# A change to a kernel

A Trainium2 kernel in raw Bass. Each change is traced through the code before it is run; then its result is given, and at the end why.

## The inputs

From the reference program:

~~~python
kernel_name = 'mk_adaln_d1_jaxref_r4_5d569c'
~~~

The reference program's inputs, by name, type and shape:

~~~text
L0_attn_x: float32 [4, 2048, 256]
L0_attn_head_dim_mask: int32 [128]
L0_attn_w_q: float32 [256, 128]
L0_attn_w_k: float32 [256, 128]
L0_attn_w_v: float32 [256, 128]
L0_attn_w_o: float32 [128, 256]
L0_ffn_shared_gate: float32 [512, 256]
L0_ffn_shared_up: float32 [512, 256]
L0_ffn_shared_down: float32 [256, 512]
L0_ffn_gate_w: float32 [8, 256, 512]
L0_ffn_up_w: float32 [8, 256, 512]
L0_ffn_down_w: float32 [8, 512, 256]
L0_ffn_router_w: float32 [8, 256]
L0_ffn_routing_bias: float32 [8]
L0_c: float32 [4, 256]
L0_wmod: float32 [256, 1536]
~~~

## The kernel

This version passes the check below. Parts that the changes do not touch are left out, as marked.

~~~python
from contextlib import ExitStack
import numpy as np
import concourse.bass as bass
from concourse import mybir
F32 = mybir.dt.float32
F32R = mybir.dt.float32r
BF16 = mybir.dt.bfloat16
I32 = mybir.dt.int32
U32 = mybir.dt.uint32
ALU = mybir.AluOpType
ACT = mybir.ActivationFunctionType
AX_X = mybir.AxisListType.X
P = 128
# ... lines 14 to 16 left out
def product(pe, out, l_hi, l_lo, r_hi, r_lo, first=True, last=True):
# ... lines 18 to 23 left out
def attention_phase(nc, d, x, cT_in, wmod, wqkv, wo, mask, router_w, router_bias):
    NB, S, H = x.shape
    D = P
    HC = H // P
    NT = S // P
    GQ = 256
    NG = S // GQ
    ALL = NB * NG
    SCALE = float(D) ** -0.5
    PAIR = 1024
    HALF = NT // 2
    RING = 3 * HALF
    QS = NG + 1
    with ExitStack() as ctx:
        sb = lambda n, s, t: ctx.enter_context(nc.sbuf_tensor(n, s, t))
        sem = lambda n: ctx.enter_context(nc.semaphore(n))
        s_pair = [ctx.enter_context(nc.psum_tensor(f"s_pair{i}", [P, PAIR], F32)) for i in range(2)]
        t_pair = ctx.enter_context(nc.psum_tensor("t_pair", [P, PAIR], F32))
        o_bank = ctx.enter_context(nc.psum_tensor("o_bank", [P, 512], F32))
        y_bank = ctx.enter_context(nc.psum_tensor("y_bank", [P, 512], F32))
        rows, ident = d.mod_rows, d.ident
        W = d.piece
        region = lambda n, s, t, o: nc.alloc_sbuf_tensor_at(n, s, t, offset=o)
        at = lambda k: d.z_at + 4 * S * k
        kT_hi, kT_lo = ([region(f"{n}{a}", [P, S], F32R, at(4 * a + k)) for a in range(2)]
                        for k, n in enumerate(("kT_hi", "kT_lo")))
        v_hi, v_lo = ([region(f"{n}{a}", [P, NT, D], F32R, at(4 * a + k + 2)) for a in range(2)]
                      for k, n in enumerate(("v_hi", "v_lo")))
        at = lambda k: d.w_shared_at + 4 * k
        XS = region("XS", [P, 3, 2, H], F32, at(0))
        w_hi, w_lo = (region(n, [P, HC, 3 * D], F32R, at(6 * H + 3 * D * HC * k)) for k, n in enumerate(("w_hi", "w_lo")))
        o = 6 * H + 6 * D * HC
        hT_hi, hT_lo = (region(n, [P, HC, GQ], F32R, at(o + HC * GQ * k)) for k, n in enumerate(("hT_hi", "hT_lo")))
# ... lines 57 to 90 stand in the diff
        negmax = sb("negmax", [P, 2], F32)
# ... lines 92 to 98 stand in the diff
        w_loaded, wo_loaded = sem("w_loaded"), sem("wo_loaded")
        x_in = [sem(f"x_in{i}") for i in range(3)]
# ... lines 101 to 103 left out
        mod_mm, mod_fix, row_fix, rows_moved = sem("mod_mm"), sem("mod_fix"), sem("row_fix"), sem("rows_moved")
        row_copied = sem("row_copied")
        wo_split = sem("wo_split")
# ... lines 107 to 111 left out
        s_mm, max_done, exp_done = sem("s_mm"), sem("max_done"), sem("exp_done")
# ... lines 113 to 115 left out
        y_mm, x1_done = sem("y_mm"), sem("x1_done")
# ... lines 117 to 142 left out
        def ring(G, k):
# ... lines 144 to 221 left out
            def normalise(m):
                pool.wait_ge(rstd_done, 2 * m + 2)
                for t in range(2):
                    pool.tensor_scalar(XS[:, m % 3, t, :], XS[:, m % 3, t, :], mv[:, m % 3, t, 0:1],
                                       rstd[:, m % 3, t:t + 1], ALU.subtract, ALU.mult).then_inc(xhat_done, 1)
# ... lines 227 to 291 left out
        def _(act):
# ... lines 293 to 342 left out
            def exps(G, c, h):
                t = 2 * G + c
                act.wait_ge(max_done, 4 * t + 4)
                act.activation(prob[:, c, PAIR * h:PAIR * h + PAIR], s_pair[h][:], ACT.Exp,
                               bias=negmax[:, c:c + 1], accum_out=esum[:, G % 2, c, h:h + 1]).then_inc(exp_done, 1)
            def high(G, c, h, i, n):
                act.wait_ge(t_mm, turned_at(G, c, h, i + n - 1))
                r = ring(G, HALF * h + 4 * i)
                act.activation(pT_hi[:, r:r + 4 * n, P * c:P * c + P],
                               t_pair[:, 512 * i:512 * (i + n)].rearrange("p (k q) -> p k q", q=P),
                               ACT.Copy).then_inc(t_hi, 1)
            def output_high(G):
                act.wait_ge(o_mm, G + 1)
                act.activation(oT_hi[:], o_bank[:, 0:GQ], ACT.Copy).then_inc(oT_hi_done, 1)
            def modulation_row(n):
                act.wait_ge(mod_mm, n + 2)
                act.activation(row_buf[:, n, :], o_bank[0:NB, :], ACT.Copy).then_inc(row_copied, 1)
            act.wait_ge(mod_mm, 1)
            act.wait_ge(w_split, 4)
            for G in range(ALL):
                m = G + NG
# ... lines 364 to 369 stand in the diff
                    modulation_row(0)
                if has_m(m):
# ... lines 372 to 387 left out
                    output_high(G - 1)
                high(G, 1, 0, 0, 1)
# ... lines 390 to 397 stand in the diff
                if m > NG:
                    pe.wait_ge(vq_lo_done, 2 * m)
                elif m >= 2:
                    pe.wait_ge(vt_done, 2 * m - 2)
                for t in range(2):
                    pe.wait_ge(xhat_done, 2 * m + t + 1)
                    for c in range(HC):
                        mm = pe.transpose(x_home(m)[:, GQ * c + P * t:GQ * c + P * t + P],
                                          XS[:, m % 3, t, P * c:P * c + P], ident[:])
                mm.then_inc(x_mm, 1)
            def project_rows(out, which, m):
                hi, lo = h_of(m)
                for c in range(HC):
                    mm = product(pe, out, w_hi[:, c, which * D:which * D + D], w_lo[:, c, which * D:which * D + D],
# ... lines 412 to 425 left out
            def turn_values(m):
                pe.wait_ge(v_copied, m - NG + 1)
                pe.wait_ge(vq_lo_done, 2 * m + 1)
                for t in range(2):
                    mm = pe.transpose(vq_home(m)[:, P * t:P * t + P], vt[:, m % 2, P * t:P * t + P], ident[:])
# ... lines 431 to 445 left out
            for w in range(2):
                for hc in range(HC):
                    for k in range(HC):
                        o = w * H + hc * P
                        mm = pe.matmul(o_bank[:, (w * HC + hc) * NB:(w * HC + hc + 1) * NB],
# ... lines 451 to 487 left out
            def turn(G, c, h):
                pe.wait_ge(exp_done, 4 * G + 2 * c + h + 1)
                for i in range(2):
                    if h == 1:
                        pe.wait_ge(t_lo, split_at(G, c, 0, i))
                    elif i == 0 and (G or c):
                        pe.wait_ge(t_lo, 6 * G + 3 * c)
                    for k in range(4):
                        o = PAIR * h + 512 * i + P * k
                        mm = pe.transpose(t_pair[:, 512 * i + P * k:512 * i + P * k + P], prob[:, c, o:o + P], ident[:])
                    mm.then_inc(t_mm, 1)
            def values(G, h):
# ... lines 500 to 507 left out
                for k in range(HALF * h, HALF * h + HALF):
                    mm = product(pe, o_bank[:, 0:GQ], v_hi[b % 2][:, k, :], v_lo[b % 2][:, k, :],
# ... lines 510 to 512 left out
            def project(G):
# ... lines 514 to 520 left out
                for c in range(2):
                    mm = product(pe, y_bank[:, H * c:H * c + H], oT_hi[:, P * c:P * c + P],
# ... lines 523 to 527 left out
            for G in range(ALL):
# ... lines 529 to 547 left out
                turn(G, 1, 0)
                if G + 1 < ALL:
                    scores(G + 1, 0, 0)
                if G >= 1:
                    project(G - 1)
# ... lines 553 to 562 stand in the diff
            def statistics(m):
                dve.wait_ge(x_in[m % 3], 16 * (m // 3 + 1))
# ... lines 565 to 569 left out
            def normalise(m):
                dve.wait_ge(rstd_done, 2 * m + 2)
                for t in range(2):
                    dve.tensor_scalar(XS[:, m % 3, t, :], XS[:, m % 3, t, :], mv[:, m % 3, t, 0:1],
                                      rstd[:, m % 3, t:t + 1], ALU.subtract, ALU.mult).then_inc(xhat_done, 1)
            def rows_low(m):
                dve.wait_ge(hT_hi_done, m + 1)
                hi, lo = h_of(m)
                dve.tensor_tensor(lo, vt[:, m % 2, :].rearrange("p (c q) -> p c q", c=HC), hi.bitcast(F32),
                                  ALU.subtract).then_inc(hT_lo_done, 1)
            def keys_low(m):
                dve.wait_ge(k_hi_done, m + 1)
                hi, lo = k_of(m)
                dve.tensor_tensor(lo, k_home(m), hi.bitcast(F32), ALU.subtract).then_inc(k_lo_done, 1)
# ... lines 584 to 658 left out
            def output_low(G):
                dve.wait_ge(oT_hi_done, G + 1)
                dve.tensor_tensor(oT_lo[:], o_bank[:, 0:GQ], oT_hi[:].bitcast(F32), ALU.subtract).then_inc(oT_lo_done, 1)
            def residual(G):
# ... lines 663 to 665 left out
                for c in range(2):
                    tile = XR[:, G % 3, c, :]
                    dve.scalar_tensor_tensor(out=tile, in0=y_bank[:, H * c:H * c + H],
                                             scalar=rden[:, G % 2, c:c + 1], in1=tile,
                                             op0=ALU.mult, op1=ALU.add).then_inc(x1_done, 1)
            def residual_statistics(G):
                for c in range(2):
                    dve.wait_ge(x1_done, 2 * G + c + 1)
                    dve.bn_stats(d.stats1[:, 2 * G + c, :], XR[:, G % 3, c, :]).then_inc(d.stats1_done, 1)
# ... lines 675 to 678 left out
            for G in range(ALL):
                m = G + NG
                if G == 4:
                    dve.wait_ge(d.router_split, 1)
                    dve.tensor_tensor(d.rw_both[:, :, d.E:2 * d.E], d.rw_raw[:], d.rw_both[:, :, 0:d.E].bitcast(F32),
                                      ALU.subtract).then_inc(d.router_split, 1)
# ... lines 685 to 688 left out
                    residual_statistics(G - 2)
                for b in range(NB - 1):
# ... lines 691 to 696 stand in the diff
                low(G, 0, 0, 1, 1)
                first_max(G, 1)
# ... lines 699 to 703 left out
                    values_low(m)
                if has_m(m + 3):
# ... lines 706 to 711 stand in the diff
                    first_max(G + 1, 0)
                if G >= 1:
# ... lines 714 to 724 stand in the diff
    pass
def inside(n, count):
    return not isinstance(n, int) or 0 <= n < count
def gated_blocks(ctx, nc, d, tag, count, H, I):
    HC, IC = H // P, I // P
    HALF_IC = IC // 2
    f = Namespace()
    sb = lambda n, s, t: ctx.enter_context(nc.sbuf_tensor(f"{tag}_{n}", s, t))
    sem = lambda n: ctx.enter_context(nc.semaphore(f"{tag}_{n}"))
# ... lines 734 to 753 stand in the diff
        return (aT_hi[:, at, :], aT_lo[:, at, :]) if at < 3 else (f.fourth[0][:], f.fourth[1][:])
    def up_home(k):
        return (u_bank, a_bank)[k % 2]
    def pe_turn_rows(pe, m, columns, rows, ready, value, free=None, taken=0):
# ... lines 758 to 760 left out
        elif inside(m - 1, count):
            pe.wait_ge(f.xT_lo_done, m)
        for c in range(columns):
            mm = pe.transpose(x_bank[:, P * c:P * c + P], rows(c), d.ident[:])
        mm.then_inc(f.xT_mm, 1)
    def pe_turn_two(pe, m, rows, ready, value):
        pe.wait_ge(ready, value)
        pe.wait_ge(f.xT_lo_done, m)
        for c in range(HC):
            for t in range(2):
                o = P * (2 * c + t)
                mm = pe.transpose(x_bank[:, o:o + P], rows(c, t), d.ident[:])
        mm.then_inc(f.xT_mm, 2)
    def pe_pair_gate_up(pe, m, k, weights, up_free, value, beside=iter(())):
# ... lines 775 to 777 left out
        flat = lambda t, c: t[:, k // 2 % 2, c, :, :].rearrange("p t n -> p (t n)")
        for out, hi, lo, done in ((g_bank, *weights[0], f.gate_mm), (up_home(k), *weights[1], f.up_mm)):
            if done is f.up_mm and inside(value - 1, count):
                pe.wait_ge(up_free, value)
            for i in range(HALF_IC):
                o = P * (HALF_IC * (k % 2) + i)
                for c in range(HC):
                    x_hi, x_lo = flat(xT_hi, c), flat(xT_lo, c)
                    w_hi, w_lo = hi(c)[:, o:o + P], lo(c)[:, o:o + P]
                    for n, (w, x) in enumerate(((w_hi, x_hi), (w_hi, x_lo), (w_lo, x_hi))):
                        mm = pe.matmul(out[:, 2 * P * i:2 * P * i + 2 * P], w, x, start=(c == 0 and n == 0),
                                       stop=(c == HC - 1 and n == 2))
                        if i == HALF_IC - 1 and c == HC - 1 and n == 2:
                            mm.then_inc(done, 1)
# ... lines 792 to 794 left out
    def pe_pair_down(pe, t, homes, weights, parts=(0, 1)):
        hi, lo = weights[2]
        for half in parts:
            a_hi, a_lo = aT_home(homes[half])
            for i in range(HALF_IC):
                c = HALF_IC * half + i
                o = 2 * P * i + P * t
                mm = product(pe, f.y_bank[t][:, 0:H], a_hi[:, o:o + P], a_lo[:, o:o + P],
                             hi(c), lo(c), c == 0, c == IC - 1)
# ... lines 804 to 812 stand in the diff
    def act_pair_products_high(act, m, at):
        act.wait_ge(f.prod_done, m + 1)
        act.activation(aT_home(at)[0], prod[:], ACT.Copy).then_inc(f.aT_hi_done, 1)
    def act_silu(act, m):
# ... lines 817 to 825 stand in the diff
                          ALU.subtract).then_inc(f.xT_lo_done, 2)
    def dve_pair_products_low(dve, m, at):
        dve.wait_ge(f.aT_hi_done, m + 1)
        dve.tensor_tensor(aT_home(at)[1], prod[:], aT_home(at)[0].bitcast(F32),
                          ALU.subtract).then_inc(f.aT_lo_done, 1)
    def dve_products(dve, m, up):
# ... lines 832 to 835 left out
        dve.tensor_tensor(prod[:], silu_g[:], up[:, 0:I], ALU.mult).then_inc(f.prod_done, 1)
# ... lines 837 to 839 left out
    f.act_both_high, f.act_two_high, f.act_silu = act_both_high, act_two_high, act_silu
    f.act_pair_products_high = act_pair_products_high
# ... lines 842 to 847 stand in the diff
    second = lambda k: d.stats1[:, tb, 3 * k + 2]
    gap, both, squares = d.mean_gap[:, tb], d.mean_sum[:, tb], d.squares[:, tb]
    dve.tensor_tensor(gap, mean(0), mean(1), ALU.subtract).then_inc(d.moments, 1)
    dve.tensor_tensor(both, mean(0), mean(1), ALU.add).then_inc(d.moments, 1)
    dve.tensor_tensor(squares, second(0), second(1), ALU.add).then_inc(d.moments, 1)
    dve.wait_ge(d.moments, 5 * b + 3)
    dve.scalar_tensor_tensor(out=gap, in0=gap, scalar=(d.row - 4) / 4.0, in1=gap,
                             op0=ALU.mult, op1=ALU.mult).then_inc(d.moments, 1)
    dve.wait_ge(d.moments, 5 * b + 4)
    dve.tensor_tensor(squares, squares, gap, ALU.add).then_inc(d.moments, 1)
def deviations(pool, d, b):
# ... lines 859 to 863 left out
    pool.tensor_tensor(d.rstd[:, tb], d.mean_gap[:, tb], d.minus_half[:], ALU.pow).then_inc(d.rstd_done, 1)
def offsets(dve, d, first, last):
    tb = slice(d.TB * first, d.TB * last + d.TB)
    dve.wait_ge(d.rstd_done, 2 * last + 2)
    dve.scalar_tensor_tensor(out=d.offset[:, tb], in0=d.mean_sum[:, tb], scalar=-0.5, in1=d.rstd[:, tb],
                             op0=ALU.mult, op1=ALU.mult).then_inc(d.offset_done, 1)
def keep_busy(pe, d, out, n):
    for _ in range(n):
        pe.matmul(out[:, 0:4 * P].rearrange("p (k n) -> p k n", k=4), d.before[:],
                  d.ones[:].unsqueeze(1).to_broadcast([P, 4, P]), start=True, stop=True)
def columns_of(parts, lo_at, o, n):
    return lambda c: parts[:, o + n * c:o + n * c + n], lambda c: parts[:, lo_at + o + n * c:lo_at + o + n * c + n]
def ffn_phase(nc, d, out):
    E, I, W, ROW = d.E, d.I, d.piece, d.row
    H = ROW - 4
    HC, IC = H // P, I // P
    NB, NT, TB = d.NB, d.NT, d.TB
    T = P * NT
    STEPS = d.steps
    ALL = STEPS + d.extra
# ... lines 884 to 887 left out
    GROUPS = len(d.groups)
    GS = STEPS // GROUPS
    RING = d.ring
# ... lines 891 to 896 left out
    for i in range(LATE):
# ... lines 898 to 903 left out
        first = len(chunk_order)
# ... lines 905 to 909 left out
    PIECE = I
    PIECES = 4 * W // PIECE
    Z, rows = d.Z, d.mod_rows
    with ExitStack() as ctx:
        sb = lambda n, s, t: ctx.enter_context(nc.sbuf_tensor(n, s, t))
        sem = lambda n: ctx.enter_context(nc.semaphore(n))
        f = gated_blocks(ctx, nc, d, "f", L0 + LATE, H, I)
        w_hi_done, w_lo_done = sem("w_hi_done"), sem("w_lo_done")
        x_bank, l_bank, r_bank = f.bank[3], f.bank[6], f.bank[7]
        rw_both, bias = d.rw_both, d.bias_col
        rw_hi = rw_both[:, :, 0:E]
        spare = d.spare
# ... lines 922 to 930 stand in the diff
        f.fourth = [nc.alloc_sbuf_tensor_at(n, [P, I], F32R, offset=more_at + 4 * (2 * H + I * k))
                    for k, n in enumerate(("aT_hi3", "aT_lo3"))]
        o = 2 * H + 2 * I
        late_norm = of_two(more[:, o:o + 2 * H])
        assert o + 2 * H <= SLOT
        h = more[:, SLOT:SLOT + 4 * ROW].rearrange("p (s t h) -> p s t h", s=2, t=2)
        o = SLOT + 4 * ROW
        y, late_vt = (of_two(more[:, o + 2 * H * k:o + 2 * H * k + 2 * H]) for k in range(2))
        assert o + 4 * H <= 2 * SLOT
        rstd, offset = d.rstd, d.offset
# ... lines 941 to 950 left out
        slot = rest
        best1, code1, best2, code2, total, gap, place2 = (
            sb(n, [P, GS, 2], F32) for n in ("best1", "code1", "best2", "code2", "total", "gap", "place2"))
        base = sb("base", [P, GROUPS + 1, E], F32)
# ... lines 955 to 962 left out
        behind = h_rows[PLAN_GROUP % RING].rearrange("p s t h -> p (s t h)")[:, 0:B * E].rearrange(
# ... lines 964 to 967 left out
        expert_of = sb("expert_of", [1, B + 1], F32)
        packed = sb("packed", [1, PACKS], F32)
# ... lines 970 to 976 stand in the diff
        logit_done, prob_done = sem("logit_done"), sem("prob_done")
        route, rank_mm, placed = sem("route"), sem("rank_mm"), sem("placed")
        sent = [sem(f"sent{i}") for i in range(RING)]
# ... lines 980 to 997 left out
        def at(j):
# ... lines 999 to 1007 left out
        def experts(eng, j):
            at_pack = at(j // 2 if isinstance(j, int) else half(j, 0))
            packed = eng.value_load(d.table[0:1, 1, at_pack], min_val=0, max_val=E ** 4 - 1)
            return [(packed >> (LOG_E * k)) & (E - 1) for k in range(4)]
        def raw_half(e, n):
            parts = d.w_all[:, ds(e & 1, 1) if not isinstance(e, int) else slice(e, e + 1), 0:2 * W].bitcast(F32)
            return parts.rearrange("p o (a n) -> p (o a) n", n=I)[:, :, I // 2 * n:I // 2 * n + I // 2]
        def of_half(t, n):
# ... lines 1016 to 1026 stand in the diff
            return STEPS + s if s < d.extra else L0 + s - d.extra
        def single_norm(s):
# ... lines 1029 to 1036 left out
        def _(sp):
            sp.dma_start(rows[:, :, 0:H], d.mod_d.rearrange("o (b n) -> o b n", b=NB)[:, :, 3 * H:4 * H]
                         .to_broadcast([P, NB, H])).then_inc(gate_loaded, 16)
            for j in range(2):
                for k in range(HC):
                    src = d.mod_d.rearrange("o (b j c p) -> p (o j) c b", b=NB, j=4, c=HC)[:, j + 1, k, :]
                    sp.dma_start(d.mod_cols[:, j, k, :], src, allow_slow_non_contiguous=True).then_inc(gate_loaded, 16)
# ... lines 1044 to 1051 left out
            def load_weights(e, k, n):
                o = n * k
                part, at_w = (o // W) % 2, o % W
# ... lines 1055 to 1059 left out
            for e in range(E):
                row = sp.value_load(free_i[0:1, e:e + 1], min_val=0, max_val=d.all_rows - 2 * P)
# ... lines 1062 to 1101 left out
        def _(pool):
# ... lines 1103 to 1118 left out
            def load(j, par):
                row = pool.value_load(d.table[0:1, 0, at(j)], min_val=0, max_val=d.all_rows - 2 * P)
# ... lines 1121 to 1146 left out
        def _(act):
            def normalise(m):
                if m % TB == 0:
                    act.wait_ge(offset_done, m // TB + 1)
                    for k in (m // TB, m // TB + NB // 2):
                        act.wait_ge(x_loaded[k], 16)
# ... lines 1153 to 1162 stand in the diff
                n = STEPS + s
                act.activation(single_norm(s), Z[:, d.home(n), :], ACT.Identity, scale=rstd[:, n:n + 1],
                               bias=offset[:, n:n + 1]).then_inc(single_done, 1)
            def single_high(s):
                m = step_of(s)
                b = (STEPS + s) // TB
                act.wait_ge(f.xT_mm, m + 1)
                if s == 0:
                    act.wait_ge(gate_loaded, 80)
                if s >= 2:
                    act.wait_ge(f.xT_lo_done, step_of(s - 2) + 1)
                for c in range(HC):
                    act.activation(single_vt(s)[:, P * c:P * c + P], x_bank[:, P * c:P * c + P], ACT.Identity,
                                   scale=d.mod_cols[:, 1, c, b:b + 1], bias=d.mod_cols[:, 0, c, b:b + 1]
                                   ).then_inc(vt_done, 1)
                act.wait_ge(vt_done, HC * s + HC)
                act.activation(f.pair_rows(f.xT_hi, m), single_vt(s).rearrange("p (c t) -> p c t", t=P),
                               ACT.Copy).then_inc(f.xT_hi_done, 1)
            def split_high(j, n, e):
                if isinstance(e, int):
                    act.wait_ge(sent[1], ONCE * (GROUPS // RING))
                    act.wait_ge(d.w_ready, 64)
                else:
# ... lines 1186 to 1196 stand in the diff
                elif n + 3 < ALL:
                    normalise_single(n + 3 - STEPS)
                if n >= 1:
                    f.act_pair_products_high(act, n - 1, home(n - 1))
                if n + 2 < STEPS:
                    act.wait_ge(logit_mm, n // 2 + 1)
                    f.act_both_high(act, n + 2, n + 2)
# ... lines 1204 to 1210 left out
                if n < STEPS and n % 2 == 0:
# ... lines 1212 to 1214 left out
                    act.activation(logits_T[:], l_bank[0:2 * E, :], ACT.Identity, bias=bias[:]).then_inc(logit_copied, 1)
# ... lines 1216 to 1267 left out
        def _(pe):
            def router(n):
                def small(part, c, low):
# ... lines 1271 to 1275 left out
                    mm = pe.matmul(l_bank[0:2 * E, o:o + 2 * P], rw_both[:, c, :], x, start=(c == 0), stop=(c == HC - 1))
# ... lines 1277 to 1281 left out
            def turn_logits(n):
                pe.wait_ge(logit_copied, n // 2 + 1)
                for i in range(2):
                    for part in range(2):
                        o = 2 * P * part + P * i
                        k = 2 * E * (2 * i + part)
                        mm = pe.transpose(l_bank[:, k:k + 2 * E], logits_T[:, o:o + P], d.ident[0:2 * E, 0:2 * E])
                mm.then_inc(logit_turned, 1)
            def ranks(g):
# ... lines 1291 to 1294 left out
                pe.matmul(r_bank[:, 0:wide], d.before[:], picks, start=True, stop=False)
                for s in range(1, 2 * size):
                    pe.matmul(r_bank[:, E * s:wide], d.ones[:], picks[:, 0:wide - E * s], start=False,
                              stop=s == 2 * size - 1)
                for t in range(2 * size):
                    mm = pe.matmul(r_bank[:, wide:wide + E], d.ones[:], picks[:, E * t:E * t + E],
                                   start=(t == 0), stop=(t == 2 * size - 1))
# ... lines 1302 to 1308 stand in the diff
                    s = tile_of(m) - STEPS
                    after_single = s not in (0, d.extra)
                    f.pe_turn_rows(pe, m, HC, lambda c: single_norm(s)[:, P * c:P * c + P], single_done, s + 1,
                                   vt_done if after_single else None, HC * s)
# ... lines 1313 to 1330 left out
            def down_pair(m):
                pe.wait_ge(f.aT_lo_done, m + 2)
# ... lines 1333 to 1346 stand in the diff
                if n % 2 and n >= 3:
                    down_pair(n - 3)
                if n % GS == 1 and 1 <= n // GS <= GROUPS:
                    ranks(n // GS - 1)
                routed = n < STEPS and n % 2 == 0
# ... lines 1352 to 1357 stand in the diff
            whole = lambda parts, g: lambda c: parts[:, HC * g + c, :]
            current = [(whole(d.w_cur_hi, g), whole(d.w_cur_lo, g)) for g in range(2)]
# ... lines 1360 to 1388 left out
            for k in range(2):
                pe.wait_ge(f.aT_lo_done, last + k + 1)
                for t in range(2):
                    if k == 0:
                        bank_free(last + t)
                    f.pe_pair_down(pe, t, (home(last), home(last + 1)), shared_weights, (k,))
# ... lines 1395 to 1407 stand in the diff
                dve.tensor_tensor(f.pair_rows(f.xT_lo, m), single_vt(s).rearrange("p (c t) -> p c t", t=P),
                                  f.pair_rows(f.xT_hi, m).bitcast(F32), ALU.subtract).then_inc(f.xT_lo_done, 1)
            def add_logits(n):
                dve.wait_ge(logit_turned, n // 2 + 1)
                parts = l_bank[:, 0:8 * E].rearrange("p (q k e) -> p q e k", k=2, e=E)
                pair = logits[:, n % GS:n % GS + 2, :, :].rearrange("p t s e -> p (t s) e")
                dve.tensor_reduce(pair, parts, AX_X, ALU.add).then_inc(logit_done, 1)
            def gated(m):
# ... lines 1416 to 1418 left out
                dve.tensor_tensor(gys[m >= L0][:, m % 2, :], f.y_bank[m % 2][:, 0:H], rows[:, tile_of(m) // TB, 0:H],
                                  ALU.mult).then_inc(f.y_out, 1)
            def shared_out(m):
                dve.wait_ge(f.y_out, shared_count(m))
                z = Z[:, d.home(tile_of(m)), :]
                dve.tensor_tensor(z, gys[m >= L0][:, m % 2, :], z, ALU.add).then_inc(gy_done, 1)
# ... lines 1425 to 1456 left out
            def scores(g):
                first, size = d.groups[g]
# ... lines 1459 to 1546 left out
            def split_low(j, n, e):
                dve.wait_ge(w_hi_done, 2 * j + n + 1)
                dve.tensor_tensor(of_half(d.w_cur_lo, n), raw_half(e, n), of_half(d.w_cur_hi, n).bitcast(F32),
                                  ALU.subtract).then_inc(w_lo_done, 1)
            def gate_chunk(k):
# ... lines 1552 to 1556 left out
                dve.tensor_tensor(slots[:, k % SLOTS], slots[:, k % SLOTS], gate, ALU.mult).then_inc(gated_done, 1)
            def output_chunk(k):
# ... lines 1559 to 1562 left out
                dve.tensor_tensor(own, own, slots[:, k % SLOTS], ALU.add).then_inc(out_done, 1)
            def add_late(i):
                k = chunk_order.index((ALL + i) // C)
                m = L0 + i
                dve.wait_ge(f.y_mm, m + 1)
                dve.wait_ge(y_sum[k % SLOTS], 16 * (k // SLOTS + 1))
# ... lines 1569 to 1582 stand in the diff
                    offsets(dve, d, NB - 1, NB - 1)
                if n + 3 < STEPS:
                    scale(n + 3)
                if n >= 3:
                    gated(n - 3)
                if n + 3 < STEPS:
                    shift(n + 3)
# ... lines 1590 to 1620 left out
            def step(j, par):
                if par == 0:
                    who[:] = experts(dve, j)
                first = isinstance(j, int) and j == 0
# ... lines 1625 to 1676 left out
    d.ident = sb("ident", [P, P], F32)
    d.minus_half = sb("minus_half", [P, 16], F32)
    d.before = sb("before", [P, P], BF16)
# ... lines 1680 to 1704 left out
        H = d.row - 4
# ... lines 1706 to 1719 left out
def layer(nc, x, mask, cT_in, wmod, wqkv, wo, shared_gate, shared_up, shared_down, router_w, router_bias,
          gate_w, up_w, down_w, out):
    d = Namespace()
    NB, S, H = x.shape
# ... lines 1724 to 1726 left out
    d.NB, d.NT, d.E = NB, T // P, E
# ... lines 1728 to 1733 left out
    I = shared_gate.shape[2]
    d.piece = H * I // P
    d.row = H + 4
    d.TB = S // P
    d.early = NB // 2
    d.steps = T // P // 2
    d.extra = 10
    d.ring = 4
    chunk = 4
    d.groups = [(n, chunk) for n in range(0, d.steps, chunk)]
# ... lines 1744 to 1752 left out
    with ExitStack() as ctx:
        sb = lambda n, s, t: ctx.enter_context(nc.sbuf_tensor(n, s, t))
        sem = lambda n: ctx.enter_context(nc.semaphore(n))
        d.mod_rows = sb("mod_rows", [P, NB, 3 * H], F32)
        d.stats1 = sb("stats1", [P, T // P, 6], F32)
        d.mean_gap, d.mean_sum, d.squares, d.rstd, d.offset = (
            sb(n, [P, T // P], F32) for n in ("mean_gap", "mean_sum", "squares", "rstd1", "offset1"))
# ... lines 1760 to 1766 left out
        d.x_loaded = [sem(f"x_loaded{b}") for b in range(NB)]
# ... lines 1768 to 1770 left out
        d.router_loaded, d.router_split, d.offset_done = sem("router_loaded"), sem("router_split"), sem("offset_done")
# ... lines 1772 to 1776 left out
        d.Z = nc.alloc_sbuf_tensor_at("Z", [P, T // P, H], F32, offset=d.z_at)
        d.w_shared = nc.alloc_sbuf_tensor_at("w_shared", [P, 6 * d.piece], F32R, offset=d.w_shared_at)
        d.first_half = (0, NB // 2)
        batches = [b + NB // 2 * k for b in range(NB // 2) for k in range(2)]
        d.home = lambda n: d.TB * batches.index(n // d.TB) + n % d.TB
        def load_rows(sp, b):
            t = d.home(d.TB * b)
# ... lines 1784 to 1798 stand in the diff
        d.pad = sb("pad", [P, d.row], F32)
        d.block_rows = sb("block_rows", [P, d.pairs, 2], F32)
        d.table = sb("table", [1, 2, d.blocks], I32)
        d.ends_i = sb("ends_i", [1, E], I32)
        d.I = I
        ffn_phase(nc, d, out.rearrange("b (p t) h -> b p t h", p=P))
def kernel(**inputs):
# ... lines 1806 to 1809 left out
    H = a["wmod"].shape[0]
    E, _, I = a["ffn_gate_w"].shape
# ... lines 1812 to 1838 left out
~~~

## The check

Each version is built for the chip and then run in the instruction-level simulator with its race detector on. The run must end, and the outputs must be finite and agree with the reference within bounds. A version can fail by a data race, a semaphore race, a deadlock, NaN or inf, wrong values, a read of memory that it has not written, or a refusal by the build. The simulator fills memory that was never written with NaN and refuses most reads of bytes that still belong to an earlier tile.

## Change 1, to the kernel above

~~~diff
--- before.py
+++ after.py
@@ -57,34 +57,31 @@
         vt = region("vt", [P, 2, 512], F32, at(o + 2 * HC * GQ))
         piece_hi = region("piece_hi", [P, W], F32R, at(o + 2 * HC * GQ + 1024))
         assert o + 2 * HC * GQ + 1024 + W <= 6 * W
-        XR = sb("XR", [P, 3, 2, H], F32)
+        prob = sb("prob", [P, 2, S], F32)
+        flat = prob[:, :, :].rearrange("p a s -> p (a s)")
+        assert nc.sbuf_base == d.h0_at
         wo_masked = sb("wo_masked", [P, H], F32)
         wo_gated = sb("wo_gated", [P, H], F32)
+        sign = sb("sign", [NB, H], F32)
+        piece_raw = sb("piece_raw", [P, W], F32)
         wo_hi = sb("wo_hi", [P, 2, H], F32R)
+        assert nc.sbuf_base >= d.h0_at + 8 * (d.steps // len(d.groups)) * d.row
+        XR = sb("XR", [P, 3, 2, H], F32)
         wo_lo = sb("wo_lo", [P, 2, H], F32R)
         mask_i = sb("mask_i", [P, 1], I32)
         mask_f = sb("mask_f", [P, 1], F32)
         cT = sb("cT", [P, HC, NB], F32)
         ce = sb("ce", [P, HC, NB], F32)
-        sign = sb("sign", [NB, H], F32)
         mod_cols = sb("mod_cols", [P, 2, HC, NB], F32)
         stats = sb("stats", [P, 3, 2, 6], F32)
         mv = sb("mv", [P, 3, 2, 2], F32)
         veps = sb("veps", [P, 3, 2], F32)
         rstd = sb("rstd", [P, 3, 2], F32)
-        qT_hi = sb("qT_hi", [P, QS, GQ], F32R)
-        qT_lo = sb("qT_lo", [P, QS, GQ], F32R)
-        prob = sb("prob", [P, 2, S], F32)
-        flat = prob[:, :, :].rearrange("p a s -> p (a s)")
         wmod_rows = region("wmod_rows", [P, 2, HC, 512], F32, d.z_at + 4 * S * 5)
         wmod_sb = flat[:, 0:HC * 6 * H].rearrange("p (k n) -> p k n", k=HC)
         w_raw = flat[:, HC * 6 * H:HC * (6 * H + 3 * D)].rearrange("p (k n) -> p k n", k=HC)
         wo_raw = flat[:, HC * (6 * H + 3 * D):HC * (6 * H + 3 * D) + H]
         row_buf = XR[0:NB, :, :, :].rearrange("p a t h -> p (a t h)")[:, 0:4 * H].rearrange("p (k n) -> p k n", k=2)
-        pT_hi = sb("pT_hi", [P, RING, GQ], F32R)
-        pT_lo = sb("pT_lo", [P, RING, GQ], F32R)
-        early_hi = pT_hi[:, 0:NT, :].rearrange("p (m c) q -> p m c q", c=HC)
-        early_lo = pT_lo[:, 0:NT, :].rearrange("p (m c) q -> p m c q", c=HC)
         oT_hi = sb("oT_hi", [P, GQ], F32R)
         oT_lo = sb("oT_lo", [P, GQ], F32R)
         bmax = sb("bmax", [P, 2, 3], F32)
@@ -92,7 +89,14 @@
         esum = sb("esum", [P, 2, 2, 2], F32)
         den = sb("den", [P, 2, 2], F32)
         rden = sb("rden", [P, 2, 2], F32)
-        piece_raw = sb("piece_raw", [P, W], F32)
+        pT_hi = sb("pT_hi", [P, RING, GQ], F32R)
+        pT_lo = sb("pT_lo", [P, RING, GQ], F32R)
+        early_hi = pT_hi[:, 0:NT, :].rearrange("p (m c) q -> p m c q", c=HC)
+        early_lo = pT_lo[:, 0:NT, :].rearrange("p (m c) q -> p m c q", c=HC)
+        assert nc.sbuf_base <= d.xT_at
+        qT_hi = sb("qT_hi", [P, QS, GQ], F32R)
+        qT_lo = sb("qT_lo", [P, QS, GQ], F32R)
+        assert nc.sbuf_base >= d.xT_at + 48 * H
         PIECES = len(d.matrices)
         piece_in, piece_split, piece_out = sem("piece_in"), sem("piece_split"), sem("piece_out")
         c_loaded, cols_loaded, rows_loaded = sem("c_loaded"), sem("cols_loaded"), sem("rows_loaded")
@@ -364,6 +368,12 @@
                 if G == 2:
                     act.wait_ge(d.router_loaded, 32)
                     act.activation(d.rw_both[:, :, 0:d.E], d.rw_raw[:], ACT.Copy).then_inc(d.router_split, 1)
+                if G == ALL - 1:
+                    act.wait_ge(wo_split, 3 * NB)
+                    act.wait_ge(piece_out, 32 * PIECES)
+                    act.wait_ge(d.offset_done, 1)
+                    for b in d.first_half:
+                        act.wait_ge(d.x_loaded[b], 16)
                 exps(G, 0, 0)
                 exps(G, 0, 1)
                 if G == 0:
@@ -390,8 +400,14 @@
                 high(G, 1, 0, 1, 1)
                 if has_m(m + 1):
                     rows_high(m + 1)
+                if G == ALL - 1:
+                    for m in range(2):
+                        normalise_rows(act, d, m)
                 high(G, 1, 1, 0, 2)
+            next_rows = s_pair[1][:, 512:1024]
+            both_high(act, d, next_rows, 0, 0)
             output_high(ALL - 1)
+            both_high(act, d, next_rows, 1, 1)
         @block.tensor
         def _(pe):
             def turn_rows(m):
@@ -553,10 +569,15 @@
                 turn(G, 1, 1)
                 if G + 1 < ALL:
                     scores(G + 1, 0, 1)
+            next_rows = s_pair[1][:, 512:1024]
+            pe.wait_ge(exp_done, 4 * ALL)
+            turn_rows_of(pe, d, next_rows, 0)
             values(ALL - 1, 0)
             values(ALL - 1, 1)
+            pe.wait_ge(d.xT_lo_done, 1)
+            turn_rows_of(pe, d, next_rows, 1)
             project(ALL - 1)
-            keep_busy(pe, d, s_pair[0], 4)
+            keep_busy(pe, d, s_pair[0], 7)
             pe.wait_ge(x1_done, 2 * ALL)
         @block.vector
         def _(dve):
@@ -691,6 +712,8 @@
                     if G == NG * (b + 1) + 2:
                         dve.wait_ge(d.stats1_done, 2 * NG * (b + 1))
                         join_statistics(dve, d, b)
+                if G == NG * (NB - 1) + 4:
+                    offsets(dve, d, 0, NB - 2)
                 if has_m(m):
                     keys_low(m)
                 low(G, 0, 0, 0, 1)
@@ -706,6 +729,8 @@
                     statistics(m + 3)
                 if G >= 1:
                     output_low(G - 1)
+                if G == ALL - 1:
+                    dve.wait_ge(rows_moved, 32)
                 low(G, 1, 0, 0, 1)
                 low(G, 1, 0, 1, 1)
                 if G + 1 < ALL:
@@ -714,11 +739,16 @@
                     residual(G - 1)
                 if G + 1 < ALL:
                     second_max(G + 1, 0)
+            scale_rows(dve, d, 0)
+            shift_rows(dve, d, 0)
             low(ALL - 1, 1, 1, 0, 2)
+            both_low(dve, d, s_pair[1][:, 512:1024], 0, 0)
+            scale_rows(dve, d, 1)
+            shift_rows(dve, d, 1)
             denominators(ALL - 1)
+            output_low(ALL - 1)
+            both_low(dve, d, s_pair[1][:, 512:1024], 1, 1)
             residual_statistics(ALL - 2)
-            offsets(dve, d, 0, NB - 2)
-            output_low(ALL - 1)
             residual(ALL - 1)
             residual_statistics(ALL - 1)
 class Namespace:
@@ -734,20 +764,21 @@
     f.bank = [ctx.enter_context(nc.psum_tensor(f"{tag}_bank{i}", [P, 512], F32)) for i in range(8)]
     g_bank, u_bank, a_bank, x_bank = f.bank[0:4]
     f.y_bank = f.bank[4:6]
-    xT_hi, xT_lo = sb("xT_hi", [P, 3, HC, 2, P], F32R), sb("xT_lo", [P, 3, HC, 2, P], F32R)
+    xT_hi, xT_lo = d.xT_hi, d.xT_lo
     f.xT_hi, f.xT_lo = xT_hi, xT_lo
     silu_g, prod = sb("silu_g", [P, I], F32), sb("prod", [P, I], F32)
     aT_hi, aT_lo = sb("aT_hi", [P, 3, I], F32R), sb("aT_lo", [P, 3, I], F32R)
-    f.xT_mm, f.xT_hi_done, f.xT_lo_done = sem("xT_mm"), sem("xT_hi_done"), sem("xT_lo_done")
+    gap = d.xT_at - nc.sbuf_base
+    assert gap >= 0
+    sb("gap", [P, gap // 4], F32)
+    sb("xT_room", [P, 12 * H], F32)
+    f.xT_mm, f.xT_hi_done, f.xT_lo_done = d.xT_mm, d.xT_hi_done, d.xT_lo_done
     f.gate_mm, f.up_mm, f.silu_done, f.prod_done = sem("gate_mm"), sem("up_mm"), sem("silu_done"), sem("prod_done")
     f.aT_mm, f.aT_hi_done, f.aT_lo_done = sem("aT_mm"), sem("aT_hi_done"), sem("aT_lo_done")
     f.y_mm, f.y_out = sem("y_mm"), sem("y_out")
     of_two = x_bank[:, 0:2 * HC * P].rearrange("p (c t n) -> p c t n", c=HC, t=2)
     def pair_rows(t, k):
         return t[:, k // 2 % 2, :, k % 2, :]
-    def both_rows(t, k):
-        first = k // 2 % 2
-        return t[:, first:3:2 - first, :, k % 2, :]
     def two_rows(t, slot):
         return t[:, slot, :, :, :]
     def aT_home(at):
@@ -804,9 +835,7 @@
         if parts[-1] == 1:
             mm.then_inc(f.y_mm, 1)
     def act_both_high(act, m, k):
-        act.wait_ge(f.xT_mm, m + 1)
-        act.activation(both_rows(xT_hi, k), x_bank[:, 0:2 * HC * P].rearrange("p (s c t) -> p s c t", s=2, c=HC),
-                       ACT.Copy).then_inc(f.xT_hi_done, 1)
+        both_high(act, d, x_bank, m, k)
     def act_two_high(act, m, slot):
         act.wait_ge(f.xT_mm, m + 2)
         act.activation(two_rows(xT_hi, slot), of_two, ACT.Copy).then_inc(f.xT_hi_done, 2)
@@ -817,9 +846,7 @@
         act.wait_ge(f.gate_mm, m + 1)
         act.activation(silu_g[:], g_bank[:, 0:I], ACT.Silu).then_inc(f.silu_done, 1)
     def dve_both_low(dve, m, k):
-        dve.wait_ge(f.xT_hi_done, m + 1)
-        dve.tensor_tensor(both_rows(xT_lo, k), x_bank[:, 0:2 * HC * P].rearrange("p (s c t) -> p s c t", s=2, c=HC),
-                          both_rows(xT_hi, k).bitcast(F32), ALU.subtract).then_inc(f.xT_lo_done, 1)
+        both_low(dve, d, x_bank, m, k)
     def dve_two_low(dve, m, slot):
         dve.wait_ge(f.xT_hi_done, m + 2)
         dve.tensor_tensor(two_rows(xT_lo, slot), of_two, two_rows(xT_hi, slot).bitcast(F32),
@@ -842,6 +869,41 @@
     f.dve_both_low, f.dve_two_low, f.dve_products = dve_both_low, dve_two_low, dve_products
     f.dve_pair_products_low = dve_pair_products_low
     return f
+def rows_at(d, m):
+    return d.h_rows[m // d.GS % d.ring][:, :, m % d.GS, 0:d.row - 4]
+def both_halves(d, m, k):
+    H = d.row - 4
+    b = m // d.TB
+    return d.mod_rows[:, b:b + d.NB // 2 + 1:d.NB // 2, k * H:k * H + H]
+def both_rows(t, k):
+    first = k // 2 % 2
+    return t[:, first:3:2 - first, :, k % 2, :]
+def normalise_rows(act, d, m):
+    for part in range(2):
+        n = m + d.steps * part
+        act.activation(rows_at(d, m)[:, part, :], d.Z[:, d.home(n), :], ACT.Identity, scale=d.rstd[:, n:n + 1],
+                       bias=d.offset[:, n:n + 1]).then_inc(d.norm_done, 1)
+def scale_rows(dve, d, m):
+    dve.wait_ge(d.norm_done, 2 * m + 2)
+    dve.tensor_tensor(rows_at(d, m), rows_at(d, m), both_halves(d, m, 2), ALU.mult).then_inc(d.scaled_done, 1)
+def shift_rows(dve, d, m):
+    dve.wait_ge(d.scaled_done, m + 1)
+    dve.tensor_tensor(rows_at(d, m), rows_at(d, m), both_halves(d, m, 1), ALU.add).then_inc(d.rows_ready, 1)
+def turn_rows_of(pe, d, bank, m):
+    HC = (d.row - 4) // P
+    pe.wait_ge(d.rows_ready, m + 1)
+    for c in range(2 * HC):
+        mm = pe.transpose(bank[:, P * c:P * c + P], rows_at(d, m)[:, c // HC, P * (c % HC):P * (c % HC) + P], d.ident[:])
+    mm.then_inc(d.xT_mm, 1)
+def turned_both(bank):
+    return bank[:, 0:4 * P].rearrange("p (s c t) -> p s c t", s=2, c=2)
+def both_high(act, d, bank, m, k):
+    act.wait_ge(d.xT_mm, m + 1)
+    act.activation(both_rows(d.xT_hi, k), turned_both(bank), ACT.Copy).then_inc(d.xT_hi_done, 1)
+def both_low(dve, d, bank, m, k):
+    dve.wait_ge(d.xT_hi_done, m + 1)
+    dve.tensor_tensor(both_rows(d.xT_lo, k), turned_both(bank), both_rows(d.xT_hi, k).bitcast(F32),
+                      ALU.subtract).then_inc(d.xT_lo_done, 1)
 def join_statistics(dve, d, b):
     tb = slice(d.TB * b, d.TB * b + d.TB)
     mean = lambda k: d.stats1[:, tb, 3 * k + 1]
@@ -922,9 +984,9 @@
         SLOT = 2 * GS * ROW
         in_slot = lambda ap: ap.rearrange("p (s t h) -> p s t h", s=2, t=GS)
         of_two = lambda ap: ap.rearrange("p (a n) -> p a n", a=2)
-        more = sb("more_rows", [P, 2 * SLOT], F32)
-        more_at = nc.sbuf_base - 8 * SLOT
-        h_rows = [in_slot(part[:, o:o + SLOT]) for part, o in ((spare, 0), (spare, 4 * W), (more, 0), (more, SLOT))]
+        more, more_at = d.more, d.more_at
+        h_rows = d.h_rows = [d.h_rows[0]] + [in_slot(part[:, o:o + SLOT])
+                                             for part, o in ((spare, 4 * W), (more, 0), (more, SLOT))]
         early_norm, early_vt, early_gys = (of_two(spare[:, SLOT + 2 * H * k:SLOT + 2 * H * k + 2 * H]) for k in range(3))
         assert SLOT + 6 * H <= 4 * W
         gys = [early_gys, of_two(more[:, 0:2 * H])]
@@ -970,7 +1032,7 @@
         free_i = sb("free_i", [1, E], I32)
         x_loaded, gate_loaded = d.x_loaded, sem("s_gate_loaded")
         router_split, offset_done = d.router_split, d.offset_done
-        norm_done, scaled_done, rows_ready = sem("norm_done"), sem("scaled_done"), sem("rows_ready")
+        norm_done, scaled_done, rows_ready = d.norm_done, d.scaled_done, d.rows_ready
         single_done, vt_done = sem("single_done"), sem("f_vt_done")
         gy_done = sem("gy_done")
         logit_mm, logit_copied, logit_turned = sem("logit_mm"), sem("logit_copied"), sem("logit_turned")
@@ -1016,11 +1078,6 @@
             return t[:, :, I // 2 * n:I // 2 * n + I // 2]
         def place_of(j, par, n):
             return ALL + 2 * j + n, ALL + 2 * par + n
-        def both_halves(m, o):
-            b = m // TB
-            return rows[:, b:b + NB // 2 + 1:NB // 2, o:o + H]
-        def rows_at(m):
-            return h_rows[m // GS % RING][:, :, m % GS, 0:H]
         def home(m):
             return m % 3 if m < ALL else (0, 3, 1, 2)[(m - ALL) % 4]
         def step_of(s):
@@ -1153,10 +1210,7 @@
                 g = m // GS
                 if m % GS == 0 and g >= RING:
                     act.wait_ge(sent[g % RING], ONCE * (g // RING))
-                for part in range(2):
-                    n = m + STEPS * part
-                    act.activation(rows_at(m)[:, part, :], Z[:, d.home(n), :], ACT.Identity, scale=rstd[:, n:n + 1],
-                                   bias=offset[:, n:n + 1]).then_inc(norm_done, 1)
+                normalise_rows(act, d, m)
             def normalise_single(s):
                 if s >= 2:
                     act.wait_ge(f.xT_mm, step_of(s - 2) + 1)
@@ -1186,11 +1240,7 @@
                     act.wait_ge(f.up_mm, 2 * j + (ALL + n - 1))
                     act.wait_ge(d.w_ready, 16 * PIECES * e + 64)
                 act.activation(of_half(d.w_cur_hi, n), raw_half(e, n), ACT.Copy).then_inc(w_hi_done, 1)
-            normalise(0)
-            normalise(1)
-            f.act_both_high(act, 0, 0)
             normalise(2)
-            f.act_both_high(act, 1, 1)
             for n in range(ALL):
                 if n + 3 < STEPS:
                     normalise(n + 3)
@@ -1302,7 +1352,7 @@
                 mm.then_inc(rank_mm, 1)
             def turn(m):
                 if m < STEPS:
-                    ap = rows_at(m)
+                    ap = rows_at(d, m)
                     f.pe_turn_rows(pe, m, 2 * HC, lambda c: ap[:, c // HC, P * (c % HC):P * (c % HC) + P],
                                    rows_ready, m + 1)
                 else:
@@ -1333,14 +1383,10 @@
                 for t in range(2):
                     bank_free(m + t)
                     f.pe_pair_down(pe, t, (home(m), home(m + 1)), shared_weights)
-            keep_busy(pe, d, r_bank, 10)
-            turn(0)
-            keep_busy(pe, d, r_bank, 4)
-            turn(1)
             pe.wait_ge(router_split, 2)
             pe.wait_ge(d.shared_ready, 16)
             for n in range(ALL):
-                if n + 2 < ALL:
+                if 0 < n < ALL - 2:
                     turn(n + 2)
                 elif n + 1 == ALL:
                     turn_two(0, 0)
@@ -1352,6 +1398,8 @@
                 if routed and n:
                     pe.wait_ge(logit_done, n // 2)
                 f.pe_pair_gate_up(pe, n, n, shared_weights, f.prod_done, n - 1, router(n) if routed else iter(()))
+                if n == 0:
+                    turn(2)
                 if routed:
                     turn_logits(n)
             pe.wait_ge(plan, PLAN)
@@ -1395,13 +1443,9 @@
         @block.vector
         def _(dve):
             def scale(m):
-                dve.wait_ge(norm_done, 2 * m + 2)
-                dve.tensor_tensor(rows_at(m), rows_at(m), both_halves(m, 2 * H),
-                                  ALU.mult).then_inc(scaled_done, 1)
+                scale_rows(dve, d, m)
             def shift(m):
-                dve.wait_ge(scaled_done, m + 1)
-                dve.tensor_tensor(rows_at(m), rows_at(m), both_halves(m, H),
-                                  ALU.add).then_inc(rows_ready, 1)
+                shift_rows(dve, d, m)
             def single_low(s):
                 m = step_of(s)
                 dve.wait_ge(f.xT_hi_done, m + 1)
@@ -1569,14 +1613,8 @@
                 part = slots[:, k % SLOTS, (ALL + i) % C, :]
                 dve.tensor_tensor(part, f.y_bank[m % 2][:, 0:H], part, ALU.add).then_inc(f.y_out, 1)
             dve.tensor_copy(base[:, 0, :], d.first_row[:, 0:E]).then_inc(d.base_set, 1)
-            scale(0)
-            shift(0)
-            scale(1)
-            shift(1)
-            f.dve_both_low(dve, 0, 0)
             scale(2)
             shift(2)
-            f.dve_both_low(dve, 1, 1)
             join_statistics(dve, d, NB - 1)
             for n in range(ALL):
                 if n == 2:
@@ -1784,15 +1822,29 @@
             sp.dma_start(d.Z[:, t:t + d.TB, :], d.x1[S * b:S * b + S, :].rearrange("(p t) h -> p t h", p=P)
                          ).then_inc(d.x_loaded[b], 16)
         d.load_rows = load_rows
+        base = nc.sbuf_base
+        d.GS = d.steps // len(d.groups)
+        slot = 2 * d.GS * d.row
+        d.h0_at = base + 16 * d.piece
+        d.xT_at = base + 87040
+        h0 = nc.alloc_sbuf_tensor_at("h0_rows", [P, slot], F32, offset=d.h0_at)
+        d.h_rows = [h0[:, 0:slot].rearrange("p (s t h) -> p s t h", s=2, t=d.GS)]
+        d.xT_hi, d.xT_lo = (nc.alloc_sbuf_tensor_at(n, [P, 3, H // P, 2, P], F32R, offset=d.xT_at + 24 * H * k)
+                            for k, n in enumerate(("xT_hi", "xT_lo")))
+        d.norm_done, d.scaled_done, d.rows_ready = sem("norm_done"), sem("scaled_done"), sem("rows_ready")
+        d.xT_mm, d.xT_hi_done, d.xT_lo_done = sem("xT_mm"), sem("xT_hi_done"), sem("xT_lo_done")
         attention_phase(nc, d, x, cT_in, wmod, wqkv, wo, mask, router_w, router_bias)
-        d.mod_cols = sb("mod_cols1", [P, 2, H // P, NB], F32)
         W = d.piece
         sb("w_block", [P, 12 * W], F32)
         at = nc.sbuf_base - 48 * W
+        assert at == base
         d.w_all = nc.alloc_sbuf_tensor_at("w_all", [P, 2, 4 * W], F32R, offset=at)
         d.w_cur_hi, d.w_cur_lo = (nc.alloc_sbuf_tensor_at(n, [P, 2 * H // P, I], F32R, offset=at + 8 * W * k)
                                   for k, n in ((4, "w_cur_hi"), (5, "w_cur_lo")))
         d.spare = nc.alloc_sbuf_tensor_at("spare_rows", [P, 8 * W], F32, offset=at + 16 * W)
+        d.mod_cols = sb("mod_cols1", [P, 2, H // P, NB], F32)
+        d.more = sb("more_rows", [P, 2 * slot], F32)
+        d.more_at = nc.sbuf_base - 8 * slot
         d.consts.numbers = sb("numbers", [P, d.blocks], F32)
         d.consts.own_rows = sb("own_rows", [P, d.pairs, 2], F32)
         d.tokens = sb("tokens", [P, d.NT], F32)
~~~

### Trace

1. The hunks, in order.
- Attention layout: `prob` moves to the bottom, then `wo_masked, wo_gated, sign, piece_raw, wo_hi`, then `XR`. `pT_*` and `qT_*` go last, with four asserts.
- ACT loop: new waits at G = ALL-1, `normalise_rows` for m = 0, 1, and `both_high` twice in the tail.
- PE tail: two row turns into `s_pair[1][:, 512:1024]`, and `keep_busy` 7 instead of 4.
- DVE: `offsets` moves to G = NG*(NB-1)+4, a wait on `rows_moved`, and scale/shift/`both_low` in the tail.
- `gated_blocks`: xT and its semaphores come from `d`, with `gap` and `xT_room` as fillers.
- Helpers become module functions. FFN: the prologue for rows 0 and 1 goes, and `turn(2)` moves after gate/up 0.
- `layer`: `h0_rows`, `xT_hi/lo` and six semaphores are made before attention. `mod_cols1` and `more` follow `w_block`.

2. Shapes. `turned_both` has c=2, so H=256. The region expressions and the assert 8S = 16*piece fit S=2048, piece=1024, I=512. The input `L0_attn_x` [4, 2048, 256] gives NB=4. Then steps=32, GS=4, row=260, slot=2080 floats (8320 B), NG=8, ALL=32.

3. Do the layout asserts hold? `prob` is 2*2048*4 = 16384 B = 16*1024. The next five tensors are 1024+1024+1024+4096+2048 = 9216 ≥ 8320. `XR` 6144 and `wo_lo` 2048 reach 33792. The small tensors and `oT_*` add about 2.5 KB, and `pT_*` at 24*256*4*2 = 49152 gives about 85500 ≤ 87040. `qT_*` adds 18432, about 103900 ≥ 87040+12288 = 99328. All hold with room for padding.

4. Does `gap >= 0` hold in the FFN? 49152 + 64 + 16640 + pad 1040 + (silu_g, prod, aT) 16384 = 83280. About 3.7 KB is left for `tokens`, `numbers`, `own_rows` and the like. `d.blocks` and `d.pairs` are not printed, so the sum cannot be finished; nothing shown exceeds it.

5. Does h0 destroy live data? `rows_at(0)` covers floats 0–255 and 1040–1295; `rows_at(1)` covers 260–515 and 1300–1555. The highest byte is 6223. `wo_hi` starts at 7168 of this region, so `project(30)` and `project(31)` still read it whole. `wo_masked` and `wo_gated` (0–2047) are guarded by `wo_split, 3 * NB`. `piece_raw` (3072–7167) is guarded by `piece_out, 32 * PIECES`, an output that follows its split. `sign` overlaps by 16 bytes (2048–2063). Its readers are left out; its place among the modulation buffers suggests early use, ahead of the waited `offset_done` at G=28. No printed line puts a late reader there.

6. Does xT destroy live qT? The first write is `both_high(..., 0, 0)` after `xT_mm >= 1`. PE issues that turn after `exp_done, 4 * ALL`, hence after the exponentials of the last scores. Every scores matmul that read qT has then ended. `pT` is kept below by the assert. Closed.

7. Is the Z data there for `normalise_rows`? m=0 needs n=0 and n=32, batches 0 and 2. Home order [0,2,1,3] puts them in the first 32768 bytes, over the a=0 key/value buffers, free after batch 2. ACT waits `x_loaded` for both and `offset_done >= 1`. `offsets(0, 2)` waits `rstd_done >= 6`, covering batch 2's rstd. Batch 2's statistics are joined at G=26, and `dve.wait_ge(d.stats1_done, 48)` is met because `residual_statistics(24)` is already issued. DVE then waits at G=28 on Pool's `deviations`. Where Pool calls it and where SP loads `first_half` are left out, so no cycle can be shown.

8. Are the modulation rows ready for DVE? `both_halves(0, 2)` reads floats 512–767 of batches 0 and 2, and k=1 reads 256–511, equal to the old offsets 2H and H. DVE waits `rows_moved, 32` at G=31. The DMAs behind that count are left out; no contrary line is printed. The FFN reload writes only `0:H`, disjoint from these columns.

9. Can the tail deadlock? ACT: norms 0,1, `high(31,1,1)`, both_high 0, output_high, both_high 1. DVE: scale/shift 0, last `low`, both_low 0, scale/shift 1, denominators, output_low, both_low 1. PE: turn 0, values, wait `xT_lo_done` 1, turn 1, project. Norms need only earlier waits; shift 0 gives `rows_ready`=1, PE turn gives `xT_mm`=1, ACT hi 1, DVE lo 1. Values need the last low, which comes before both_low 0. Values give `o_mm`, ACT output_high, DVE output_low. Turn 1 needs `rows_ready`=2, which precedes denominators on DVE. The order is acyclic.

10. Is there a PSUM conflict in `s_pair[1]`'s second bank? Its exp reads ended, and those follow the max reads. Turn 0 → ACT read → DVE read are chained, and turn 1 waits for the low. The Trainium skill's PSUM page names any two engines in one bank and quadrant as a collision; the chain prevents it. `keep_busy` writes `s_pair[0]`, whose readers ended. These operands are PE writes and fp32 ACT/DVE reads, with one PSUM input in the subtract, as that page requires.

11. Same-engine reuse: shift waits `scaled_done`, scale waits `norm_done` 2m+2. The skill's Vector page says pipeline drain alone does not protect a read after write; these semaphores do.

12. FFN continuation. ACT starts with `normalise(2)`, so the m=0 waits are skipped, but ACT met them in attention. Scale/shift 2 wait `norm_done` 6 and `scaled_done` 3; counts carry on through `d`. Rows 0 and 1 are already in xT: parts 0 and 2 at k=0,1. `both_high(2)` writes slots 1 and 2 after `logit_mm >= 1`, so router 0 has read slot 2. It waits `xT_mm >= 3`, now after gate/up 0. Gate/up 0 has no prod wait (value -1), so PE reaches `turn(2)`, and ACT then runs silu 0. n=1 turns 3, n=39 turns 41, n=41 does `turn_two`; no turn is lost or doubled.

13. Addresses across phases: spare starts at `at + 16W` with `at == base`, the same as `h0_at`. `xT_room` is 12*256*4 = 12288 B starting at `xT_at`. `mod_cols1` and `more` lie above `w_block`, off both.

14. Forecast: the new orderings that are printed close. The riskiest access is ACT writing h0 over the weight staging, closed by `wo_split`, `piece_out` and the 7168-byte start of `wo_hi`. The remaining doubt is in omitted Pool, SP and `sign` lines. A pass is expected.

Verdict before the run: it passes the check (chance of passing: 76 in 100).

### Result

The version passed the check.

## Why change 1 passed

A near version failed with a data race:

~~~text
RaceCondition: Single-core race (core 0)
WRITE(spare_rows_8969) without proper synchronization with prior op READ(XR) that updates x1_out2 to 160, but this WRITE only waited on x1_out2 >= 144. The prior op is SDMA packets on HWDGE queue of SP (qSPDynamicHW) engines 0,1,2,3,4,5,6,7,8,9,10,11,12,13,14,15 (#133 on engine 0).
Prior Instruction I-355 :  SP DMACopy wait:S[x1_done]>=60 out=[dt.float32@x1_set+1575424:[[4096, 128], [1, 512]]] in=[dt.float32@XR_set+1024:[[1536, 128], [1, 512]]] queue=qSPDynamicHW mode=Copy oob_is_err=True cce_op=AluOpType.bypass single_packet=False ant_dge_precooked=True  update:S[x1_out2]+=16
[cut]
~~~

From that version to this one:

~~~diff
--- before.py
+++ after.py
@@ -66,7 +66,7 @@
         piece_raw = sb("piece_raw", [P, W], F32)
         wo_hi = sb("wo_hi", [P, 2, H], F32R)
-        wo_lo = sb("wo_lo", [P, 2, H], F32R)
         assert nc.sbuf_base >= d.h0_at + 8 * (d.steps // len(d.groups)) * d.row
         XR = sb("XR", [P, 3, 2, H], F32)
+        wo_lo = sb("wo_lo", [P, 2, H], F32R)
         mask_i = sb("mask_i", [P, 1], I32)
         mask_f = sb("mask_f", [P, 1], F32)
~~~

The place that decides is `XR` against the second half of `spare`. Measured from `d.h0_at`, the five tensors before `XR` take 9216 bytes, so `XR` occupies 9216–15359. The rows of group 1 start at float `4 * W`, byte 16384, which leaves 1024 bytes free. The position of `wo_lo` after `XR` keeps this true.

In the near version `wo_lo` (2048 bytes) stood first, so `XR` occupied 11264–17407. The message names the read at `XR_set+1024`, 512 floats per partition, under `S[x1_done]>=60`. That is slot 2, the result of G = 29, there at bytes 15360–17407. Row 4, part 0, takes 16384–17407: exactly the last 1024 bytes of that slot. The write is likely `normalise(4)` through `normalise_rows`; the message gives only `spare_rows_8969`. It had waited for `x1_out2 >= 144`, while the outgoing DMA raises it to 160.

The deciding rule comes from the message: a write needs proper synchronization with the DMA that reads those bytes, and a wait for less than that DMA's full count does not give it. The DMA page of the Trainium skill agrees that only the full increment shows completion.

`early_norm`, `early_vt` and `early_gys` (together 8320–14463) still overlap all three slots of `XR`. Their ordering lies in left-out lines, and the pass shows that the checker found it ordered.

On a chip. No chip run of this version is shown, and a pass in the simulator leaves that open.

The trace in hindsight. The forecast was right, but no step measured the place that the near version broke. Step 3 came closest: it placed `XR` and `wo_lo` up to 33792, which gives the passing range, yet compared it only with the asserts. Step 13 located `spare` without laying its group 1 rows, at byte 16384, over `XR`.

The numbers in steps 3, 4 and 5 recount correctly. The DMA offset 1575424 is row 6154, tile 10 of batch 3, and fits `NB` = 4 with G = 29. Steps 4, 5, 7 and 8 rested on left-out lines: the remaining FFN tensors, late readers of `sign`, the Pool and SP calls, and the DMAs behind `rows_moved`. The pass settles these for the checker.

To carry over. When a buffer is moved inside a region that the next phase reuses, lay every later sub-range over it in bytes, not only the first one, and check that each overlapping write is properly synchronized with the full completion of whatever last uses those bytes, here a DMA.
